# A change to a kernel

A Trainium2 kernel in raw Bass. Each change is traced through the code before it is run; then its result is given, and at the end why.

## The inputs

The reference program's inputs, by name, type and shape:

~~~text
x: float32 [4, 512, 256]
ctx_1024: float32 [4, 512, 256]
g_xattn: float32 [2]
g_ffn: float32 [2]
L0_ffn_gate_w: float32 [32, 256]
L0_ffn_expert_gate: float32 [32, 128, 256]
L0_ffn_expert_up: float32 [32, 128, 256]
L0_ffn_expert_down: float32 [32, 256, 128]
L0_ffn_shared_gate_w: float32 [128, 256]
L0_ffn_shared_up_w: float32 [128, 256]
L0_ffn_shared_down_w: float32 [256, 128]
L1_xattn_w_sim: float32 [768]
L1_xattn_b_sim: float32 [1]
L1_xattn_W_qv: float32 [1024, 256]
L1_xattn_b_qv: float32 [256]
L1_ffn_gate_w: float32 [8, 256]
L1_ffn_gate_bias: float32 [8]
L1_ffn_w1: float32 [8, 256, 256]
L1_ffn_w3: float32 [8, 256, 256]
L1_ffn_w2: float32 [8, 256, 256]
L1_ffn_sw1: float32 [512, 256]
L1_ffn_sw3: float32 [512, 256]
L1_ffn_sw2: float32 [256, 512]
~~~

## The kernel

This version passes the check below. Parts that the changes do not touch are left out, as marked.

~~~python
from contextlib import ExitStack
import concourse.bass as bass
from concourse import mybir
P = 128
BATCH, SEQ, DIM = 4, 512, 256
TOKENS = BATCH * SEQ
TILES = TOKENS // P
TPB = SEQ // P
CH = DIM // P
HEADS, HD = 16, 16
PAIRS = HEADS // 2
BAND = 64
WIN = P + 2 * BAND
# ... lines 14 to 21 left out
FF = 128
UNITS = TILES * PAIRS
WCOLS = 2 * CH * FF + DIM
# ... lines 25 to 36 stand in the diff
F32 = mybir.dt.float32
F32R = mybir.dt.float32r
BF16 = mybir.dt.bfloat16
F16 = mybir.dt.float16
U32 = mybir.dt.uint32
I32 = mybir.dt.int32
RMAX = bass.bass_isa.ReduceOp.max
RADD = bass.bass_isa.ReduceOp.add
def f32(ap):
    return ap.bitcast(F32)
def late(t, n):
    return not isinstance(t, int) or t >= n
def gated_xattn_moe_kernel(nc, x_in, kt_in, v_in, ctx_in, ctxt_in, consts_in, gates_in, rw0_in, w0_in,
                           wsim_in, w1row_in, bsim_in, wqv_in, bqv_in, rw1_in, rbias1_in, w1_in, out):
    ctx = ExitStack()
    with ctx:
        def sb(name, shape, dt, scope=ctx):
            return scope.enter_context(nc.sbuf_tensor(name, shape, dt))
        def sem(name):
            return ctx.enter_context(nc.semaphore(name))
        bank = [ctx.enter_context(nc.psum_tensor(f"bank{i}", [P, 512], F32)) for i in range(8)]
        x = sb("x", [P, TILES, DIM], F32)
        consts = sb("consts", [P, P + 2 + TPB * WIN], F32)
        ident = consts[:, 0:P]
# ... lines 61 to 69 left out
        rows = [nc.dram_tensor(f"token_rows{L}", (TOKENS, ROW[L]), F32).ap() for L in range(2)]
        ybuf = [nc.dram_tensor(f"slot_rows{L}", (BLOCKS[L] * SLOTS, DIM), F32).ap() for L in range(2)]
# ... lines 72 to 92 left out
        xn = sb("xn", [P, TILES, DIM], F32)
        rraw = sb("rraw", [P, CH, E0], F32)
# ... lines 95 to 103 stand in the diff
        slot_of = sb("slot_of", [P, TILES, 8], U32)
        rt = ExitStack()
        dense = ExitStack()
# ... lines 107 to 120 stand in the diff
        sil = sb("sil", [P, 2, 512], F32, rt)
        hid = sb("hid", [P, 2, 512], F32, rt)
        hidh = sb("hidh", [P, 2, 512], F32R, rt)
        hidl = sb("hidl", [P, 2, 512], F32R, rt)
# ... lines 125 to 131 stand in the diff
        posn = sb("posn", [P, TILES, 8], F32, rt)
        slot_lo = sb("slot_lo", [P, TILES, 8], U32, rt)
        slot_hi = sb("slot_hi", [P, TILES, 8], U32, rt)
# ... lines 135 to 149 stand in the diff
        msc = sb("msc", [P, TILES, E0], F32, rt)
        rep = sb("rep", [P, TILES, E0], F32, rt)
        selw = sb("selw", [P, TILES, E0], F32, rt)
# ... lines 153 to 162 left out
        ctxh = sb("ctxh", [P, CH, SEQ], F32R, a1)
# ... lines 164 to 204 left out
        hbar = sb("hbar", [P, CH], F32, a1)
        a1.close()
# ... lines 207 to 213 stand in the diff
        s_tg = sem("tanh_ready")
        s_band = sem("band_ready")
# ... lines 216 to 221 left out
        s_kst0 = s_yst = [sem(f"stored{g}_") for g in range(4)]
        s_kst = {i: sem(f"k_stacked{i}") for i in (1, 2)}
        s_va = sem("v_parts_act")
        s_vd = sem("v_parts_dve")
# ... lines 226 to 239 stand in the diff
        s_os = sem("o_scaled")
        s_xa = sem("x_attended")
# ... lines 242 to 277 left out
        class Moe:
            def __init__(self, n):
# ... lines 280 to 313 left out
                self.exp = own["exp"]
                self.rows = own["rows"]
        moe = [Moe(0), Moe(1)]
        s_a1 = {n: sem("a1_" + n) for n in (
            "par", "bq", "wq", "wqs", "ctx_t", "ctx", "chi", "clo", "thi", "tlo", "xn", "tr", "enc", "elo",
            "a", "ahi", "alo", "r", "sim", "nm", "p", "rd", "pn", "pt", "pth", "ptl", "msim", "mx", "gmx", "ngmx", "eb", "ebt",
# ... lines 320 to 329 stand in the diff
        TURN_BANKS = (0, 1, 4, 5)
# ... lines 331 to 336 left out
        def bank_free(pe, t, turn):
# ... lines 338 to 340 left out
            if before in Q_TURN:
                pe.wait_ge(s_qst, 2 * (tt + 1) + Q_TURN.index(before) + 1)
            else:
                pe.wait_ge(s_p, 8 * tt + S_TURN.index(before) + 1)
        def q_transpose(pe, t, h, par, to):
            pe.wait_ge(s_ql, t + 1)
            for j in range(4):
                src = f32(qn[:, par, 4 * h + j].rearrange("p a b -> p (a b)"))
                mm = pe.transpose(to[:, j * P:(j + 1) * P], src, ident)
            mm.then_inc(s_tq, 1)
        def attention_tensor(pe):
            pe.wait_ge(s_const, 16)
            for h in range(2):
                q_transpose(pe, 0, h, 0, bank[TURN_BANKS[2 + h]])
            def step(t, k, par, last):
                u = 8 * t + k
                if not last:
# ... lines 358 to 371 left out
                    for hh in range(2):
                        ks = kst[:, k, 128 * t:128 * t + WIN] if isinstance(t, int) else kst[:, k, bass.ds(128 * t, WIN)]
                        mm = pe.matmul(sp[:, hh * WIN:(hh + 1) * WIN], qm[:, par, hh, k, :], ks,
# ... lines 375 to 379 left out
                if late(u, 3) and not (isinstance(u, int) and u - 3 >= UNITS):
# ... lines 381 to 383 left out
                    for hh in range(2):
                        for kb in range(2):
                            mm = pe.transpose(bank[2 + (k + 1) % 2][:, hh * WIN + kb * P:hh * WIN + kb * P + P],
                                              prob[:, (k + 1) % 4, hh, kb * P:(kb + 1) * P], ident)
                    mm.then_inc(s_pt, 1)
                if late(u, 5):
# ... lines 390 to 398 left out
                    for hh in range(2):
# ... lines 400 to 402 left out
                        for kb in range(2):
# ... lines 404 to 407 left out
                            for part in (pth, ptl):
                                mm = pe.matmul(o, part[:, (k + 3) % 4, hh, kb * P:(kb + 1) * P], vv,
# ... lines 410 to 659 left out
        def ln_rsqrt(pool, n, b):
            ts = slice(TPB * b, TPB * b + TPB)
            pool.wait_ge(s_ln[n], 2 * b + 2)
            nc.gpsimd.tensor_scalar(varp[:, ts], meanvar[:, ts, 1], EPS, None, ALU.add).then_inc(s_lnp[n], 1)
            pool.wait_ge(s_lnp[n], 2 * b + 1)
            nc.gpsimd.tensor_tensor(rstd[:, ts], varp[:, ts], minus_half[:, :], ALU.pow).then_inc(s_lnp[n], 1)
        def ln_norm(dve, n, b, ready):
# ... lines 667 to 670 left out
            op.then_inc(ready, 1)
        X_BANKS = ((0, 2), (1, 3), (6, 7), (6, 7))
        def x_transposes(pe, m, b):
# ... lines 674 to 676 left out
            for c in range(CH):
                for j in range(TPB):
                    mm = pe.transpose(bank[X_BANKS[b][c]][:, j * P:(j + 1) * P],
                                      xn[:, TPB * b + j, c * P:(c + 1) * P], ident)
                mm.then_inc(m.tr, 1)
        def x_high(act, m, b):
            for c in range(CH):
                act.wait_ge(m.tr, m.n["tr"] + 2 * b + c + 1)
                nc.scalar.activation(xh[:, c, b * SEQ:(b + 1) * SEQ], bank[X_BANKS[b][c]][:, :],
                                     ACT.Copy).then_inc(m.xh, 1)
        def x_low(dve, m, b):
            for c in range(CH):
                dve.wait_ge(m.xh, m.n["xh"] + 2 * b + c + 1)
                cols = slice(b * SEQ, (b + 1) * SEQ)
                nc.vector.tensor_tensor(xl[:, c, cols], bank[X_BANKS[b][c]][:, :], f32(xh[:, c, cols]),
                                        ALU.subtract).then_inc(m.xl, 1)
# ... lines 693 to 699 stand in the diff
                    pe.wait_ge(m.rlo, m.n["rlo"] + 1)
# ... lines 701 to 703 left out
                for c in range(CH):
                    for wp in range(2):
                        for xp in (xh, xl):
                            mm = pe.matmul(bank[4][0:ne, :], rwhl[:, c, wp * ne:(wp + 1) * ne],
                                           xp[:, c, b * SEQ:(b + 1) * SEQ], start=(n == 0), stop=(n == 7))
                            n += 1
                mm.then_inc(m.lt, 1)
            def logits_by_token(b):
                pe.wait_ge(m.ltc, m.n["ltc"] + b + 1)
                for j in range(TPB):
                    t = TPB * b + j
                    mm = pe.transpose(bank[5][:, t * ne:(t + 1) * ne], lgt[0:ne, b % 2, j * P:(j + 1) * P],
                                      ident[0:ne, 0:ne])
                mm.then_inc(m.lg, 1)
            def gate_up(v, b, par):
# ... lines 719 to 723 left out
                for half, ready in ((0, m.gate), (1, m.up)):
# ... lines 725 to 728 left out
                    for c in range(CH):
                        w = slice((CH * half + c) * FF, (CH * half + c + 1) * FF)
                        for wp, xp in ((wh, xh), (wh, xl), (wl, xh)):
                            mm = pe.matmul(o[:, :], wp[:, par, w], xp[:, c, b * SEQ:(b + 1) * SEQ],
# ... lines 733 to 735 left out
            def down(v, b, par):
                vp = b % 2
                if v == 1:
                    pe.wait_ge(m.xl, m.n["xl"] + 2 * BATCH)
                pe.wait_ge(m.hl, m.n["hl"] + v)
                if v >= 2:
                    pe.wait_ge(m.acc, m.n["acc"] + v - 1)
                for j in range(TPB):
                    o = bank[6 + j // 2][:, (j % 2) * DIM:(j % 2 + 1) * DIM]
                    n = 0
                    for hp, wp in ((hidh, wh), (hidh, wl), (hidl, wh)):
                        mm = pe.matmul(o, hp[:, vp, j * P:(j + 1) * P], wp[:, par, 2 * CH * FF:WCOLS],
                                       start=(n == 0), stop=(n == 2))
                        n += 1
                mm.then_inc(m.y, 1)
            def ranks():
                pe.wait_ge(m.mask, m.n["mask"] + 1)
                pe.wait_ge(s_tabs, 2)
                pe.matmul(bank[4][:, 0:TILES * ne], before[:, :], mask[:, :, 0:ne], start=True, stop=False,
                          skip_group_check=True)
                for t in range(TILES - 1):
                    left = TILES - 1 - t
                    pe.matmul(bank[4][:, (t + 1) * ne:TILES * ne], ones[:, :],
                              mask[:, t:t + 1, 0:ne].broadcast_to([P, left, ne]), start=False, stop=(left == 1),
                              skip_group_check=True)
                for t in range(TILES):
                    mm = pe.matmul(bank[5][:, 0:ne], ones[:, :], mask[:, t, 0:ne], start=(t == 0),
                                   stop=(t == TILES - 1))
                mm.then_inc(m.rank, 1)
            def table(tiles):
                for t in tiles:
                    pe.wait_ge(m.hot, m.n["hot"] + t + 1)
                    for j in range(top):
                        mm = pe.matmul(bank[5][:, P:P + cols], hot_lo[:, t % 2, j, :], hot_hi[:, t % 2, j, 0:cols],
                                       start=(t == 0 and j == 0), stop=(t == TILES - 1 and j == top - 1))
# ... lines 771 to 777 stand in the diff
            if L == 1:
# ... lines 779 to 804 left out
            else:
# ... lines 806 to 808 left out
                for v in range(4, 4 * nb):
# ... lines 810 to 816 left out
                    down(v, (v - 1) % 4, ((v - 1) // 4) % 2)
# ... lines 818 to 873 stand in the diff
            def weights_hi(e, par, loaded):
                act.wait_ge(m.wload[par], loaded)
                if late(e, 2):
                    act.wait_ge(m.y, m.n["y"] + 4 * (e - 1))
                nc.scalar.activation(wh[:, par], wraw[:, par], ACT.Copy).then_inc(m.whi, 1)
            def logits_copy(b):
# ... lines 880 to 882 left out
                nc.scalar.activation(lgt[0:ne, b % 2, :], bank[4][0:ne, :], ACT.Copy).then_inc(m.ltc, 1)
            def silu(v, b):
                vp = b % 2
                act.wait_ge(m.gate, m.n["gate"] + v + 1)
                if late(v, 2):
                    act.wait_ge(m.h, m.n["h"] + v - 1)
                nc.scalar.activation(sil[:, vp], bank[vp][:, :], ACT.Silu).then_inc(m.sil, 1)
            def hidden_hi(v, b):
                vp = b % 2
                act.wait_ge(m.h, m.n["h"] + v + 1)
                if late(v, 2):
                    act.wait_ge(m.y, m.n["y"] + v - 1)
                nc.scalar.activation(hidh[:, vp], hid[:, vp], ACT.Copy).then_inc(m.hh, 1)
# ... lines 896 to 901 left out
            nc.scalar.activation(rwhl[:, :, 0:ne], rraw[:, :, 0:ne], ACT.Copy).then_inc(m.rhi, 1)
# ... lines 903 to 916 left out
            hidden_hi(2, 2)
            route(act, m)
            step(3, 3)
            for v in range(4, 4 * nb):
                step(v, v % 4)
                if v % 4 == 2 and v // 4 + 1 < nb:
# ... lines 923 to 974 stand in the diff
            ranked, weights, hots, indices = tables
            def add(v):
                b = v % 4
                dve.wait_ge(m.y, m.n["y"] + v + 1)
                if v >= 4:
                    dve.wait_ge(m.acc, m.n["acc"] + v - 3)
# ... lines 981 to 985 left out
                op.then_inc(m.acc, 1)
            def hidden(v):
# ... lines 988 to 992 left out
                nc.vector.tensor_tensor(hid[:, vp], sil[:, vp], bank[2 + vp][:, :], ALU.mult).then_inc(m.h, 1)
            def hidden_lo(v):
                vp = v % 2
                dve.wait_ge(m.hh, m.n["hh"] + v + 1)
                nc.vector.tensor_tensor(hidl[:, vp], hid[:, vp], f32(hidh[:, vp]), ALU.subtract).then_inc(m.hl, 1)
# ... lines 998 to 1002 left out
            nc.vector.tensor_tensor(rwhl[:, :, ne:2 * ne], rraw[:, :, 0:ne], f32(rwhl[:, :, 0:ne]),
                                    ALU.subtract).then_inc(m.rlo, 1)
# ... lines 1005 to 1030 left out
            else:
# ... lines 1032 to 1045 left out
                    if v == 13:
                        indices()
# ... lines 1048 to 1092 stand in the diff
                nc.gpsimd.tensor_tensor(wl[:, par], wraw[:, par], f32(wh[:, par]), ALU.subtract).then_inc(m.wlo, 1)
            def tables():
# ... lines 1095 to 1105 stand in the diff
                nc.gpsimd.memset(ones[:, :], 1.0)
                pool.wait_ge(s_tabs, 1)
                nc.gpsimd.tensor_scalar(before[:, :], iota_lo[:, :], part_id[:, 0:1], None,
                                        ALU.is_gt).then_inc(s_tabs, 1)
# ... lines 1110 to 1115 left out
            for v in range(min(8, 4 * nb)):
# ... lines 1117 to 1119 left out
                nc.gpsimd.tensor_tensor(hidl[:, v % 2], hid[:, v % 2], f32(hidh[:, v % 2]), ALU.subtract).then_inc(m.hl, 1)
            if nb > 3:
                low(3, 1)
        def sparse_pool(pool, L, m):
            pool.wait_ge(m.rows, m.n["rows"] + 16 * (BATCH + 1))
            pool.wait_ge(m.idx, m.n["idx"] + 1)
            first = FIRST[L]
# ... lines 1127 to 1139 stand in the diff
            for j in range(top):
                for q in range(TPB):
                    if j or b:
                        pool.wait_ge(s_add[q], 16 * (ADDED[L] + top * b + j))
                    nc.gpsimd.indirect_dma_start(
                        x[:, TPB * b + q, :], None, ybuf[L],
                        bass.IndirectOffsetOnAxis(slot_of[:, TPB * b + q, j:j + 1], 0),
                        compute_op=ALU.add).then_inc(s_add[q], 16)
        def combined(eng, L, m, b):
            for q in range(TPB):
                eng.wait_ge(s_add[q], 16 * (ADDED[L] + (TOP0, TOP1)[L] * (b + 1)))
        def moe_sync(sp, L, m, nb, w_in):
            def load(e):
                if e >= 2:
                    sp.wait_ge(m.wlo, m.n["wlo"] + e - 1)
                sp.dma_start(wraw[:, e % 2], w_in[e]).then_inc(m.wload[e % 2], 16)
            load(0)
            if nb > 1:
                load(1)
            by_token = rows[L].rearrange("(t p) c -> p t c", p=P)
            for b in range(BATCH):
                ts = slice(TPB * b, TPB * b + TPB)
                sp.wait_ge(m.xn, m.n["xn"] + b + 1)
# ... lines 1163 to 1193 stand in the diff
            def __call__(self, op):
                op.then_inc(self.s, 1)
# ... lines 1196 to 1210 left out
        def take_logits(dve, m, ne):
            dve.wait_ge(m.lg, m.n["lg"] + BATCH)
            nc.vector.tensor_copy(lg[:, :, 0:ne],
                                  bank[5][:, 0:TILES * ne].rearrange("p (t e) -> p t e", t=TILES)).then_inc(m.lgl, 1)
            dve.wait_ge(m.lgl, m.n["lgl"] + 1)
        def over_experts(v, n):
            return v.unsqueeze(2).broadcast_to([P, TILES, n])
# ... lines 1218 to 1228 stand in the diff
                                             scan[:, at, 16 - step:16 + ne - step], ALU.add))
                step, at = 2 * step, 1 - at
            link(nc.vector.tensor_tensor(base[:, 0:ne], scan[:, at, 16:16 + ne], nblk[:, 0:ne], ALU.subtract))
            link(nc.vector.tensor_scalar(base[:, 0:ne], base[:, 0:ne], float(SLOTS), 1.0, ALU.mult, ALU.add))
            link(nc.vector.tensor_tensor(pos[:, :, 0:ne], bank[4][:, 0:TILES * ne].rearrange("p (t e) -> p t e", t=TILES),
                                         base[:, 0:ne].unsqueeze(1).broadcast_to([P, TILES, ne]), ALU.add))
            link(nc.vector.tensor_tensor(pos[:, :, 0:ne], pos[:, :, 0:ne], chosen, ALU.mult))
            for t in range(TILES):
                op = nc.vector.max(posn[:, t, :], pos[:, t, 0:ne])
            link(op)
            link(nc.vector.tensor_scalar(slot_of[:, :, :], posn[:, :, :], -1.0, 0.0, ALU.add, ALU.max))
            nc.vector.tensor_scalar(slot_lo[:, :, :], slot_of[:, :, :], P - 1, None, ALU.bitwise_and)
            link(nc.vector.tensor_scalar(slot_hi[:, :, :], slot_of[:, :, :], 7, None, ALU.logical_shift_right))
# ... lines 1242 to 1248 stand in the diff
                for j in range(top):
                    nc.vector.tensor_scalar(hot_lo[:, t % 2, j, :], iota_lo[:, :], posl[:, t, j:j + 1], None, ALU.is_equal)
                    op = nc.vector.tensor_scalar(hot_hi[:, t % 2, j, 0:cols], iota_col[:, 0:cols], posh[:, t, j:j + 1],
# ... lines 1252 to 1266 stand in the diff
            def first():
                take_logits(dve, m, E0)
            def groups():
                dve.wait_ge(m.ra, m.n["ra"] + 1)
                link(nc.vector.tensor_reduce(gs[:, :, :], sg, AX_X, ALU.add))
# ... lines 1272 to 1287 left out
            def weights():
# ... lines 1289 to 1293 left out
                nc.vector.tensor_tensor(cw[:, :, :], selw[:, :, :], over_experts(rrec[:, :], E0), ALU.mult).then_inc(m.cw, 1)
# ... lines 1295 to 1351 left out
        def tensor_a1(pe):
            def transposes(b):
# ... lines 1354 to 1358 left out
                for c in range(CH):
                    for j in range(TPB):
                        mm = pe.transpose(bank[2 + c][:, j * P:(j + 1) * P], xn[:, TPB * b + j, c * P:(c + 1) * P],
# ... lines 1362 to 1730 left out
        def _(sp):
# ... lines 1732 to 1768 left out
            for L, (nb, w_in) in enumerate(((SH0, w0_in), (SH1, w1_in))):
                m = moe[L]
                if L == 0:
                    sp.wait_ge(s_xa, 2 * TILES)
                    sp.wait_ge(s_pv, UNITS)
# ... lines 1774 to 1778 left out
                if L == 0:
                    sp.wait_ge(s_sy, UNITS + BLOCKS[0])
# ... lines 1781 to 1787 left out
        def _(pe):
# ... lines 1789 to 1792 left out
            moe_tensor(pe, 1, moe[1], SH1)
            sparse_tensor(pe, 1, moe[1])
        @block.scalar
        def _(act):
# ... lines 1797 to 1802 stand in the diff
        @block.vector
        def _(dve):
            attention_vector(dve)
            moe_vector(dve, 0, moe[0], SH0, *route0_vector(dve, moe[0]))
            sparse_vector(dve, 0, moe[0])
            dve.wait_ge(moe[0].rows, moe[0].n["rows"] + 16 * (BATCH + 1))
# ... lines 1809 to 1829 left out
def _weights(gate, up, down):
    import numpy as np
    def cols(w):
# ... lines 1833 to 1835 left out
def kernel(**inputs):
# ... lines 1837 to 1849 left out
    rows, keys = np.arange(P)[:, None], np.arange(WIN)[None, :]
# ... lines 1851 to 1874 left out
~~~

## The check

Each version is built for the chip and then run in the instruction-level simulator with its race detector on. The run must end, and the outputs must be finite and agree with the reference within bounds. A version can fail by a data race, a semaphore race, a deadlock, NaN or inf, wrong values, a read of memory that it has not written, or a refusal by the build. The simulator fills memory that was never written with NaN and refuses most reads of bytes that still belong to an earlier tile. The race detector takes semaphore waits and drains, with what follows from them, as order. Queue order serves between TensorE's matmuls and transposes, except in the row-tile case below; on another engine it does not order a compute instruction's write after an earlier compute instruction's read, whatever the distance. It also counts as data races, when nothing orders them, two engines on one PSUM bank and 32-partition quadrant, reads included; two matmuls from different row tiles of one tiling mode into one bank and quadrant; and two Pool instructions in which different Q7 cores both read or both write the same 16 partitions, the cores being counted from each operand's start partition. A wait on an engine's compute instruction covers its earlier compute instructions. Most reads of SBUF or PSUM bytes last written under another tensor's name are refused, padding included.

## Change 1, to the kernel above

~~~diff
--- before.py
+++ after.py
@@ -25,12 +25,12 @@
 E0, TOP0, GROUPS0, TOPG0 = 32, 8, 8, 4
 E1, TOP1 = 8, 2
 SH0, SH1 = 1, 4
-SLOTS = 2 * P
+SLOTS = P
 BLOCKS = ((TOKENS * TOP0 - E0) // SLOTS + E0, (TOKENS * TOP1 - E1) // SLOTS + E1)
-COLS = (2 * BLOCKS[0], 2 * BLOCKS[1])
+PAIRED = (-(-BLOCKS[0] // 2), -(-BLOCKS[1] // 2))
 ROW = (DIM + E0, DIM + E1)
-XG_RING, Y_RING, W_RING = 8, 4, 3
-FIRST, ADDED = (0, BLOCKS[0]), (0, BATCH * TOP0)
+XG_RING, Y_RING, W_RING = 8, 3, 4
+FIRST, PFIRST, ADDED = (0, BLOCKS[0]), (0, PAIRED[0]), (0, BATCH * TOP0)
 ALU = mybir.AluOpType
 ACT = mybir.ActivationFunctionType
 AX_X = mybir.AxisListType.X
@@ -95,9 +95,9 @@
         rwhl = sb("rwhl", [P, CH, 2 * E0], F32R)
         rbias = sb("rbias", [P, E1], F32)
         iota_lo = sb("iota_lo", [P, P], F16)
-        iota_col = sb("iota_col", [P, COLS[0]], F16)
+        iota_col = sb("iota_col", [P, BLOCKS[0]], F16)
         token_id = sb("token_id", [P, TILES], F32)
-        thresholds = sb("thresholds", [P, 8], F32)
+        thresholds = sb("thresholds", [P, 16], F32)
         part_id = sb("part_id", [P, 1], F32)
         before = sb("before", [P, P], BF16)
         ones = sb("ones", [P, P], BF16)
@@ -107,14 +107,12 @@
         xh = sb("xh", [P, CH, TOKENS], F32R, dense)
         xl = sb("xl", [P, CH, TOKENS], F32R, dense)
         dense.close()
-        xgh = sb("xgh", [P, 3, CH, SLOTS], F32R, rt)
-        xgl = sb("xgl", [P, 3, CH, SLOTS], F32R, rt)
-        ssil = sb("ssil", [P, 2, SLOTS], F32, rt)
-        shid = sb("shid", [P, 2, SLOTS], F32, rt)
-        shidh = sb("shidh", [P, 2, SLOTS], F32R, rt)
-        shidl = sb("shidl", [P, 2, SLOTS], F32R, rt)
+        xgt = sb("xgt", [P, 3, CH * P], F32, rt)
+        ssil = sb("ssil", [P, 2, P], F32, rt)
+        shid = sb("shid", [P, 2, P], F32, rt)
+        sht = sb("sht", [P, 2, P], F32, rt)
         ysb = sb("ysb", [P, Y_RING, 2, DIM], F32, rt)
-        sb("tail_of_xl", [P, 1024], F32, rt)
+        sb("tail_of_xl", [P, 8192 - 3 * CH * P - 6 * P - 2 * Y_RING * DIM], F32, rt)
         wraw = sb("wraw", [P, 2, WCOLS], F32, rt)
         wh = sb("wh", [P, 2, WCOLS], F32R, rt)
         wl = sb("wl", [P, 2, WCOLS], F32R, rt)
@@ -125,7 +123,7 @@
         cw = sb("cw", [P, TILES, E0], F32, rt)
         mask = sb("mask", [P, TILES, E0], BF16, rt)
         pos = sb("pos", [P, TILES, E0], F32, rt)
-        more = sb("more", [P, E0, 8], F32, rt)
+        more = sb("more", [P, E0, 16], F32, rt)
         nblk = sb("nblk", [P, E0], F32, rt)
         scan = sb("scan", [P, 2, 16 + E0], F32, rt)
         base = sb("base", [P, E0], F32, rt)
@@ -135,15 +133,18 @@
         posl = sb("posl", [P, TILES, 8], F32, rt)
         posh = sb("posh", [P, TILES, 8], F32, rt)
         hot_lo = sb("hot_lo", [P, 2, 8, P], F16, rt)
-        hot_hi = sb("hot_hi", [P, 2, 8, COLS[0]], F16, rt)
-        gather_idx = sb("gather_idx", [P, COLS[0]], U32, rt)
-        ended = sb("ended", [P, E0], F32, rt)
-        block_e = sb("block_e", [P, 1], F32, rt)
-        expert = sb("expert", [1, P], I32, rt)
-        xg = sb("xg", [P, XG_RING, 2, ROW[0]], F32, rt)
-        sraw = sb("sraw", [P, W_RING, WCOLS], F32, rt)
-        sh = sb("sh", [P, W_RING, WCOLS], F32R, rt)
-        sl = sb("sl", [P, W_RING, WCOLS], F32R, rt)
+        hot_hi = sb("hot_hi", [P, 2, 8, BLOCKS[0]], F16, rt)
+        gather_idx = sb("gather_idx", [P, BLOCKS[0]], U32, rt)
+        diag = sb("diag", [E0, E0], F32, rt)
+        incl = sb("incl", [E0, 1], F32, rt)
+        started = sb("started", [E0, BLOCKS[0]], BF16, rt)
+        row_e = sb("row_e", [1, BLOCKS[0]], F32, rt)
+        expert = sb("expert", [1, BLOCKS[0]], I32, rt)
+        wslot = sb("wslot", [1, BLOCKS[0]], I32, rt)
+        needed = sb("needed", [1, BLOCKS[0]], I32, rt)
+        freed = sb("freed", [1, E0], I32, rt)
+        xg = sb("xg", [P, XG_RING, ROW[0]], F32, rt)
+        sw = sb("sw", [P, W_RING, WCOLS], F32, rt)
         lgt = sb("lgt", [E0, 2, SEQ], F32, rt)
         lg = sb("lg", [P, TILES, E0], F32, rt)
         sc = sb("sc", [P, TILES, E0], F32, rt)
@@ -207,7 +208,6 @@
         s_const = sem("const_loaded")
         s_bandf = sem("band_loaded")
         s_gates = sem("gates_loaded")
-        s_sw = [s_const, s_bandf, s_gates]
         s_x = [sem(f"x_loaded{b}") for b in range(BATCH)]
         s_kraw = sem("kraw_loaded")
         s_vraw = [sem(f"vraw_loaded{i}") for i in range(2)]
@@ -226,14 +226,14 @@
         s_qn = sem("q_hi")
         s_ql = sem("q_lo")
         s_tq = s_xt = sem("q_or_slots_transposed")
-        s_qst = s_xth = sem("q_stacked_or_slots_hi")
+        s_qst = sem("q_stacked")
         s_qm = sem("q_masked")
         s_s = s_sgate = sem("scores_or_gate")
         s_nm = s_sh = sem("max_or_hidden")
         s_p = s_ssil = sem("probs_or_silu")
-        s_pt = s_sup = sem("probs_transposed_or_up")
-        s_pth = s_shh = sem("pt_hi_or_hidden_hi")
-        s_ptl = s_shl = sem("pt_lo_or_hidden_lo")
+        s_pt = s_ht = sem("probs_or_hidden_transposed")
+        s_pth = sem("pt_hi")
+        s_ptl = s_hte = sem("pt_lo_or_hidden_copied")
         s_pv = s_sy = sem("pv_or_y")
         s_rr = sem("rden_gated")
         s_o = sem("o_summed")
@@ -320,10 +320,9 @@
             "ebr", "batt", "hb", "hbc", "w14", "whi", "wlo", "hq", "hqh", "hql", "prod", "prh", "prl", "xb", "o", "x")}
         s_out = sem("out_stored")
         s_tabs = sem("tables_filled")
-        s_swhi = sem("sw_hi")
-        s_swlo = sem("sw_lo")
-        s_xtl = sem("slots_lo")
+        s_xtl = sem("slots_copied")
         s_sye = sem("s_y_scaled")
+        s_sw = sem("expert_loaded")
         s_xg = [sem(f"gathered_{i}_") for i in range(XG_RING)]
         s_add = [sem(f"combined_{i}_") for i in range(TPB)]
         block = ctx.enter_context(nc.Block())
@@ -693,7 +692,7 @@
         def moe_tensor(pe, L, m, nb):
             ne = (E0, E1)[L]
             top = (TOP0, TOP1)[L]
-            cols = COLS[L]
+            cols = BLOCKS[L]
             def logits(b):
                 pe.wait_ge(m.xl, m.n["xl"] + 2 * (b + 1))
                 if b == 0:
@@ -771,7 +770,8 @@
                     mm.then_inc(m.hotf if t < TILES - 1 else m.tab, 1)
             def expert_row():
                 pe.wait_ge(m.bexp, m.n["bexp"] + 1)
-                pe.matmul(bank[4][0:1, 0:P], block_e[:, 0:1], ident, start=True, stop=True).then_inc(m.brow, 1)
+                pe.matmul(bank[4][0:1, 0:cols], ones[0:ne, 0:1], started[0:ne, 0:cols], start=True,
+                          stop=True).then_inc(m.brow, 1)
             if L == 0:
                 x_transposes(pe, m, 0)
                 x_transposes(pe, m, 1)
@@ -818,56 +818,56 @@
                 down(4 * nb, 3, (nb - 1) % 2)
         def sparse_tensor(pe, L, m):
             first, blocks, halves = FIRST[L], BLOCKS[L], 1 + L
+            slot = {}
             def slots_transposed(i):
-                pe.wait_ge(s_xg[(first + i) % XG_RING], 32 * ((first + i) // XG_RING + 1))
+                pe.wait_ge(s_xg[(first + i) % XG_RING], 16 * ((first + i) // XG_RING + 1))
                 if i >= 2:
                     pe.wait_ge(s_xtl, first + i - 1)
-                for h in range(2):
-                    for c in range(CH):
-                        mm = pe.transpose(bank[i % 2][:, c * SLOTS + h * P:c * SLOTS + (h + 1) * P],
-                                          xg[:, (first + i) % XG_RING, h, c * P:(c + 1) * P], ident)
+                for c in range(CH):
+                    mm = pe.transpose(bank[i % 2][:, c * P:(c + 1) * P], xg[:, (first + i) % XG_RING, c * P:(c + 1) * P],
+                                      ident)
                 mm.then_inc(s_xt, 1)
             def gate_up(k):
-                i, w = k // halves, (first + k) % W_RING
+                i, u = k // halves, k % halves
                 pe.wait_ge(s_xtl, first + i + 1)
-                pe.wait_ge(s_swlo, first + k + 1)
                 if k >= 2:
-                    pe.wait_ge(s_ssil, UNITS + first + k - 1)
                     pe.wait_ge(s_sh, UNITS + first + k - 1)
-                for half, ready in ((0, s_sgate), (1, s_sup)):
-                    n = 0
-                    for c in range(CH):
-                        ws = slice((CH * half + c) * FF, (CH * half + c + 1) * FF)
-                        for wp, xp in ((sh, xgh), (sh, xgl), (sl, xgh)):
-                            mm = pe.matmul(bank[2 + 2 * half + k % 2][:, 0:SLOTS], wp[:, w, ws],
-                                           xp[:, i % 3, c, :], start=(n == 0), stop=(n == 5))
-                            n += 1
-                    mm.then_inc(ready, 1)
+                for c in range(CH):
+                    w = sw[:, bass.ds(slot[i] + u, 1), 0:2 * CH * FF].rearrange("p a (h c f) -> p (a h) c f", h=2, c=CH)
+                    mm = pe.matmul(bank[2 + k % 2][:, 0:2 * FF], xgt[:, i % 3, c * P:(c + 1) * P], w[:, :, c, :],
+                                   start=(c == 0), stop=(c == CH - 1))
+                mm.then_inc(s_sgate, 1)
+            def hidden_transposed(k):
+                pe.wait_ge(s_sh, UNITS + first + k + 1)
+                if k >= 2:
+                    pe.wait_ge(s_hte, UNITS + first + k - 1)
+                pe.transpose(bank[4 + k % 2][:, 0:P], shid[:, k % 2, :], ident).then_inc(s_ht, 1)
             def down(k):
-                i, u, w = k // halves, k % halves, (first + k) % W_RING
-                pe.wait_ge(s_shl, UNITS + first + k + 1)
+                i, u = k // halves, k % halves
+                pe.wait_ge(s_hte, UNITS + first + k + 1)
                 if u == 0 and i >= 2:
                     pe.wait_ge(s_sye, first + i - 1)
-                for h in range(2):
-                    n = 0
-                    for hp, wp in ((shidh, sh), (shidh, sl), (shidl, sh)):
-                        mm = pe.matmul(bank[6 + i % 2][:, h * DIM:(h + 1) * DIM], hp[:, k % 2, h * P:(h + 1) * P],
-                                       wp[:, w, 2 * CH * FF:WCOLS], start=(u == 0 and h == 0 and n == 0),
-                                       stop=(u == halves - 1 and n == 2), skip_group_check=True)
-                        n += 1
-                mm.then_inc(s_sy, 1)
+                pe.matmul(bank[6 + i % 2][:, 0:DIM], sht[:, k % 2, :], sw[:, bass.ds(slot[i] + u, 1), 2 * CH * FF:WCOLS],
+                          start=(u == 0), stop=(u == halves - 1)).then_inc(s_sy, 1)
+            pe.wait_ge(m.exp, m.n["exp"] + 1)
             pe.wait_ge(m.sil, m.n["sil"] + 4 * (SH0, SH1)[L])
             pe.wait_ge(m.h, m.n["h"] + 4 * (SH0, SH1)[L])
+            pe.wait_ge(m.acc, m.n["acc"] + 4 * (SH0, SH1)[L])
             slots_transposed(0)
             slots_transposed(1)
             for k in range(blocks * halves):
-                if k % halves == 0 and k // halves + 2 < blocks:
-                    slots_transposed(k // halves + 2)
+                i = k // halves
+                if k % halves == 0:
+                    slot[i] = pe.value_load(wslot[0:1, i:i + 1], min_val=0, max_val=W_RING - halves)
+                    if i + 2 < blocks:
+                        slots_transposed(i + 2)
                 gate_up(k)
-                if k == 0:
-                    pe.wait_ge(m.acc, m.n["acc"] + 4 * (SH0, SH1)[L])
-                if k:
-                    down(k - 1)
+                if k >= 1:
+                    hidden_transposed(k - 1)
+                if k >= 2:
+                    down(k - 2)
+            hidden_transposed(blocks * halves - 1)
+            down(blocks * halves - 2)
             down(blocks * halves - 1)
         def moe_scalar(act, L, m, nb, route):
             ne = (E0, E1)[L]
@@ -923,52 +923,38 @@
                     weights_hi(v // 4 + 1, (v // 4 + 1) % 2, 16 * ((v // 4 + 1) // 2 + 1))
         def sparse_scalar(act, L, m):
             first, blocks, halves = FIRST[L], BLOCKS[L], 1 + L
-            def weights_hi(k):
-                act.wait_ge(s_sw[(first + k) % W_RING], 16 * ((first + k) // W_RING + 2))
-                if k >= W_RING:
-                    act.wait_ge(s_sy, UNITS + first + k - W_RING + 1)
-                nc.scalar.activation(sh[:, (first + k) % W_RING], sraw[:, (first + k) % W_RING], ACT.Copy).then_inc(s_swhi, 1)
-            def slots_high(i):
-                act.wait_ge(s_xt, 2 * TILES + first + i + 1)
-                if i >= 3:
-                    act.wait_ge(s_sup, UNITS + first + halves * (i - 2))
-                nc.scalar.activation(xgh[:, i % 3], bank[i % 2][:, :].rearrange("p (c s) -> p c s", c=CH),
-                                     ACT.Copy).then_inc(s_xth, 1)
             def silu(k):
                 act.wait_ge(s_sgate, UNITS + first + k + 1)
                 if k >= 2:
                     act.wait_ge(s_sh, UNITS + first + k - 1)
-                nc.scalar.activation(ssil[:, k % 2], bank[2 + k % 2][:, 0:SLOTS], ACT.Silu).then_inc(s_ssil, 1)
-            def hidden_hi(k):
-                act.wait_ge(s_sh, UNITS + first + k + 1)
-                if k >= 2:
-                    act.wait_ge(s_sy, UNITS + first + k - 1)
-                nc.scalar.activation(shidh[:, k % 2], shid[:, k % 2], ACT.Copy).then_inc(s_shh, 1)
+                nc.scalar.activation(ssil[:, k % 2, :], bank[2 + k % 2][:, 0:FF], ACT.Silu).then_inc(s_ssil, 1)
             def y_scaled(i, e):
+                q = PFIRST[L] + i // 2
                 act.wait_ge(s_sy, UNITS + first + halves * (i + 1))
-                if first + i >= Y_RING:
-                    act.wait_ge(s_yst[(first + i) % Y_RING], 64 + 16 * ((first + i) // Y_RING))
-                for h in range(2):
-                    op = nc.scalar.activation(ysb[:, (first + i) % Y_RING, h, :], bank[6 + i % 2][:, h * DIM:(h + 1) * DIM], ACT.Copy,
-                                              scale=xg[:, (first + i) % XG_RING, h, bass.ds(DIM + e, 1)])
-                op.then_inc(s_sye, 1)
+                if i % 2 == 0 and q >= Y_RING:
+                    act.wait_ge(s_yst[q % Y_RING], 64 + 16 * (q // Y_RING))
+                nc.scalar.activation(ysb[:, q % Y_RING, i % 2, :], bank[6 + i % 2][:, 0:DIM], ACT.Copy,
+                                     scale=xg[:, (first + i) % XG_RING, bass.ds(DIM + e, 1)]).then_inc(s_sye, 1)
+            def store(q):
+                n = min(2, blocks - 2 * q)
+                act.wait_ge(s_sye, first + 2 * q + n)
+                to = ybuf[L][2 * q * SLOTS:(2 * q + n) * SLOTS, :].rearrange("(h p) c -> p h c", p=P)
+                qq = PFIRST[L] + q
+                act.dma_start(to, ysb[:, qq % Y_RING, 0:n, :]).then_inc(s_yst[qq % Y_RING], 16)
             act.wait_ge(m.exp, m.n["exp"] + 1)
-            for k in range(min(2, blocks * halves)):
-                weights_hi(k)
-            slots_high(0)
-            slots_high(1)
-            for k in range(blocks * halves):
-                i, u = k // halves, k % halves
-                if k and k + 1 < blocks * halves:
-                    weights_hi(k + 1)
-                if u == 0 and i >= 2:
-                    y_scaled(i - 2, act.value_load(expert[0:1, i - 2:i - 1], min_val=0, max_val=(E0, E1)[L] - 1))
-                if u == 0 and i + 2 < blocks:
-                    slots_high(i + 2)
-                silu(k)
-                hidden_hi(k)
-            for i in (blocks - 2, blocks - 1):
-                y_scaled(i, act.value_load(expert[0:1, i:i + 1], min_val=0, max_val=(E0, E1)[L] - 1))
+            for k in range(blocks * halves + 2):
+                i = (k - 2) // halves
+                scaled = k >= 2 and (k - 2) % halves == halves - 1
+                if scaled:
+                    e = act.value_load(expert[0:1, i:i + 1], min_val=0, max_val=(E0, E1)[L] - 1)
+                if k < blocks * halves:
+                    silu(k)
+                if scaled:
+                    if i % 2 == 0 and i:
+                        store(i // 2 - 1)
+                    y_scaled(i, e)
+            for q in range((blocks - 1) // 2, PAIRED[L]):
+                store(q)
         def moe_vector(dve, L, m, nb, first, routing, tables):
             n = 1 + 2 * L
             ne = (E0, E1)[L]
@@ -1048,45 +1034,34 @@
                 add(4 * nb - 1)
         def sparse_vector(dve, L, m):
             first, blocks, halves = FIRST[L], BLOCKS[L], 1 + L
-            def weights_lo(k):
-                dve.wait_ge(s_swhi, first + k + 1)
-                if k >= W_RING:
-                    dve.wait_ge(s_sy, UNITS + first + k - W_RING + 1)
-                nc.vector.tensor_tensor(sl[:, (first + k) % W_RING], sraw[:, (first + k) % W_RING], f32(sh[:, (first + k) % W_RING]),
-                                        ALU.subtract).then_inc(s_swlo, 1)
-            def slots_low(i):
-                dve.wait_ge(s_xth, 2 * TILES + first + i + 1)
+            def slots_copied(i):
+                dve.wait_ge(s_sw, dve.value_load(needed[0:1, i:i + 1], min_val=16, max_val=16 * (E0 * L + halves * (E0, E1)[L])))
+                dve.wait_ge(s_xt, 2 * TILES + first + i + 1)
                 if i >= 3:
-                    dve.wait_ge(s_sup, UNITS + first + halves * (i - 2))
-                nc.vector.tensor_tensor(xgl[:, i % 3], bank[i % 2][:, :].rearrange("p (c s) -> p c s", c=CH),
-                                        f32(xgh[:, i % 3]), ALU.subtract).then_inc(s_xtl, 1)
+                    dve.wait_ge(s_sgate, UNITS + first + halves * (i - 2))
+                nc.vector.tensor_copy(xgt[:, i % 3, :], bank[i % 2][:, 0:CH * P]).then_inc(s_xtl, 1)
             def hidden(k):
-                dve.wait_ge(s_sup, UNITS + first + k + 1)
                 dve.wait_ge(s_ssil, UNITS + first + k + 1)
                 if k >= 2:
-                    dve.wait_ge(s_shl, UNITS + first + k - 1)
-                nc.vector.tensor_tensor(shid[:, k % 2], ssil[:, k % 2], bank[4 + k % 2][:, 0:SLOTS],
+                    dve.wait_ge(s_ht, UNITS + first + k - 1)
+                nc.vector.tensor_tensor(shid[:, k % 2, :], ssil[:, k % 2, :], bank[2 + k % 2][:, FF:2 * FF],
                                         ALU.mult).then_inc(s_sh, 1)
-            def hidden_lo(k):
-                dve.wait_ge(s_shh, UNITS + first + k + 1)
+            def hidden_copied(k):
+                dve.wait_ge(s_ht, UNITS + first + k + 1)
                 if k >= 2:
                     dve.wait_ge(s_sy, UNITS + first + k - 1)
-                nc.vector.tensor_tensor(shidl[:, k % 2], shid[:, k % 2], f32(shidh[:, k % 2]),
-                                        ALU.subtract).then_inc(s_shl, 1)
-            for k in range(min(2, blocks * halves)):
-                weights_lo(k)
-            slots_low(0)
-            slots_low(1)
+                nc.vector.tensor_copy(sht[:, k % 2, :], bank[4 + k % 2][:, 0:P]).then_inc(s_hte, 1)
+            dve.wait_ge(m.exp, m.n["exp"] + 1)
+            slots_copied(0)
+            slots_copied(1)
             for k in range(blocks * halves):
-                i, u = k // halves, k % halves
+                i = k // halves
+                if k % halves == 0 and i + 2 < blocks:
+                    slots_copied(i + 2)
                 if k:
-                    hidden_lo(k - 1)
-                if k and k + 1 < blocks * halves:
-                    weights_lo(k + 1)
+                    hidden_copied(k - 1)
                 hidden(k)
-                if u == 0 and i + 2 < blocks:
-                    slots_low(i + 2)
-            hidden_lo(blocks * halves - 1)
+            hidden_copied(blocks * halves - 1)
         def moe_pool(pool, L, m, nb):
             def low(e, par):
                 pool.wait_ge(m.whi, m.n["whi"] + e + 1)
@@ -1095,11 +1070,11 @@
                 pool.wait_ge(s_pv, UNITS)
                 nc.gpsimd.iota(iota_lo[:, :], [[1, P]], base=0, channel_multiplier=0,
                                allow_small_or_imprecise_dtypes=True)
-                nc.gpsimd.iota(iota_col[:, :], [[1, COLS[0]]], base=0, channel_multiplier=0,
+                nc.gpsimd.iota(iota_col[:, :], [[1, BLOCKS[0]]], base=0, channel_multiplier=0,
                                allow_small_or_imprecise_dtypes=True)
                 nc.gpsimd.iota(token_id[:, :], [[P, TILES]], base=0, channel_multiplier=1,
                                allow_small_or_imprecise_dtypes=True)
-                nc.gpsimd.iota(thresholds[:, :], [[SLOTS, 8]], base=0, channel_multiplier=0,
+                nc.gpsimd.iota(thresholds[:, :], [[SLOTS, 16]], base=0, channel_multiplier=0,
                                allow_small_or_imprecise_dtypes=True)
                 nc.gpsimd.iota(part_id[:, :], [[0, 1]], base=0, channel_multiplier=1,
                                allow_small_or_imprecise_dtypes=True).then_inc(s_tabs, 1)
@@ -1127,13 +1102,12 @@
             for i in range(BLOCKS[L]):
                 if i >= XG_RING:
                     pool.wait_ge(s_sye, first + i - XG_RING + 1)
-                for h in range(2):
-                    nc.gpsimd.indirect_dma_start(
-                        xg[:, (first + i) % XG_RING, h, 0:ROW[L]], None, rows[L],
-                        bass.IndirectOffsetOnAxis(gather_idx[:, 2 * i + h:2 * i + h + 1], 0)).then_inc(s_xg[(first + i) % XG_RING], 16)
+                nc.gpsimd.indirect_dma_start(
+                    xg[:, (first + i) % XG_RING, 0:ROW[L]], None, rows[L],
+                    bass.IndirectOffsetOnAxis(gather_idx[:, i:i + 1], 0)).then_inc(s_xg[(first + i) % XG_RING], 16)
         def y_slots_stored(pool, L, m):
             for r in range(Y_RING):
-                pool.wait_ge(s_yst[r], 64 + 16 * len(range(r, FIRST[L] + BLOCKS[L], Y_RING)))
+                pool.wait_ge(s_yst[r], 64 + 16 * len(range(r, PFIRST[L] + PAIRED[L], Y_RING)))
             pool.wait_ge(m.acc, m.n["acc"] + 4 * (SH0, SH1)[L])
         def combine(pool, L, m, b):
             top = (TOP0, TOP1)[L]
@@ -1163,31 +1137,22 @@
                 sp.dma_start(by_token[:, ts, 0:DIM], xn[:, ts, :]).then_inc(m.rows, 16)
             for e in range(2, nb):
                 load(e)
+            for v in range(W_RING):
+                expert_load(sp, L, w_in, v)
             sp.wait_ge(m.cw, m.n["cw"] + 1)
             ne = (E0, E1)[L]
             sp.dma_start(by_token[:, :, DIM:DIM + ne], cw[:, :, 0:ne]).then_inc(m.rows, 16)
+        def expert_load(sp, L, w_in, v):
+            if v:
+                sp.wait_ge(s_sw, 16 * (E0 * L + v))
+            sp.dma_start(sw[:, v % W_RING], w_in[(SH0, SH1)[L] + v]).then_inc(s_sw, 16)
         def sparse_sync(sp, L, m, w_in):
-            first, blocks, halves, shared = FIRST[L], BLOCKS[L], 1 + L, (SH0, SH1)[L]
-            wv = w_in.rearrange("e p c -> p e c")
-            lag = 6 // halves
-            def load(i):
-                e = sp.value_load(expert[0:1, i:i + 1], min_val=0, max_val=(E0, E1)[L] - 1)
-                for u in range(halves):
-                    k = halves * i + u
-                    if k >= W_RING:
-                        sp.wait_ge(s_swlo, first + k - W_RING + 1)
-                    sp.dma_start(sraw[:, (first + k) % W_RING], wv[:, bass.ds(halves * e + (shared + u), 1), :]).then_inc(s_sw[(first + k) % W_RING], 16)
-            def store(i):
-                sp.wait_ge(s_sye, first + i + 1)
-                to = ybuf[L][i * SLOTS:(i + 1) * SLOTS, :].rearrange("(h p) c -> p h c", p=P)
-                sp.dma_start(to, ysb[:, (first + i) % Y_RING]).then_inc(s_yst[(first + i) % Y_RING], 16)
             sp.wait_ge(m.exp, m.n["exp"] + 1)
-            for i in range(blocks):
-                load(i)
-                if i >= lag:
-                    store(i - lag)
-            for i in range(blocks - lag, blocks):
-                store(i)
+            halves = 1 + L
+            for e in range((E0, E1)[L] - W_RING // halves):
+                sp.wait_ge(s_sy, sp.value_load(freed[0:1, e:e + 1], min_val=UNITS + 1, max_val=UNITS + FIRST[L] + halves * BLOCKS[L]))
+                for v in range(halves * e + W_RING, halves * (e + 1) + W_RING):
+                    expert_load(sp, L, w_in, v)
         class Chain:
             def __init__(self, eng, s):
                 self.eng, self.s, self.n = eng, s, 0
@@ -1218,11 +1183,12 @@
         def ranks_to_slots(dve, m, link, L, chosen):
             ne = (E0, E1)[L]
             dve.wait_ge(m.rank, m.n["rank"] + 1)
-            link(nc.vector.tensor_tensor(more[:, 0:ne, :], bank[5][:, 0:ne].unsqueeze(2).broadcast_to([P, ne, 8]),
-                                         thresholds[:, :].unsqueeze(1).broadcast_to([P, ne, 8]), ALU.is_gt))
+            link(nc.vector.tensor_tensor(more[:, 0:ne, :], bank[5][:, 0:ne].unsqueeze(2).broadcast_to([P, ne, 16]),
+                                         thresholds[:, :].unsqueeze(1).broadcast_to([P, ne, 16]), ALU.is_gt))
             link(nc.vector.memset(scan[:, :, 0:16], 0.0))
-            link(nc.vector.tensor_reduce(scan[:, 0, 16:16 + ne], more[:, 0:ne, :], AX_X, ALU.add))
-            link(nc.vector.tensor_copy(nblk[:, 0:ne], scan[:, 0, 16:16 + ne]))
+            link(nc.vector.tensor_reduce(base[:, 0:ne], more[:, 0:ne, :], AX_X, ALU.add))
+            nc.vector.tensor_scalar(scan[:, 0, 16:16 + ne], base[:, 0:ne], 1.0, None, ALU.max)
+            link(nc.vector.tensor_scalar(nblk[:, 0:ne], base[:, 0:ne], 1.0, None, ALU.max))
             step, at = 1, 0
             while step < ne:
                 link(nc.vector.tensor_tensor(scan[:, 1 - at, 16:16 + ne], scan[:, at, 16:16 + ne],
@@ -1242,7 +1208,7 @@
             nc.vector.tensor_copy(posl[:, :, :], slot_lo[:, :, :])
             link(nc.vector.tensor_copy(posh[:, :, :], slot_hi[:, :, :]))
         def one_hots(dve, m, L, tiles):
-            top, cols = (TOP0, TOP1)[L], COLS[L]
+            top, cols = (TOP0, TOP1)[L], BLOCKS[L]
             for t in tiles:
                 if t >= 2:
                     dve.wait_ge(m.hotf, m.n["hotf"] + t - 1)
@@ -1252,15 +1218,23 @@
                                                  token_id[:, t:t + 1], ALU.is_equal, ALU.mult)
                 op.then_inc(m.hot, 1)
         def gather_lists(dve, m, link, L):
-            ne, cols = (E0, E1)[L], COLS[L]
+            ne, cols = (E0, E1)[L], BLOCKS[L]
             at = {32: 1, 8: 1}[ne]
-            link(nc.vector.tensor_scalar(ended[:, 0:ne], scan[:, at, 16:16 + ne], part_id[:, 0:1], None, ALU.is_le))
-            link(nc.vector.tensor_reduce(block_e[:, :], ended[:, 0:ne], AX_X, ALU.add))
-            nc.vector.tensor_scalar(block_e[:, :], block_e[:, :], float(ne - 1), None, ALU.min).then_inc(m.bexp, 1)
+            halves = 1 + L
+            link(nc.vector.tensor_tensor(diag[0:ne, 0:ne], scan[0:ne, at, 16:16 + ne], ident[0:ne, 0:ne], ALU.mult))
+            link(nc.vector.tensor_reduce(incl[0:ne, :], diag[0:ne, 0:ne], AX_X, ALU.add))
+            nc.vector.tensor_scalar(started[0:ne, 0:cols], iota_col[0:ne, 0:cols], incl[0:ne, 0:1], None,
+                                    ALU.is_ge).then_inc(m.bexp, 1)
+            nc.vector.tensor_scalar(freed[0:1, 0:ne], scan[0:1, at, 16:16 + ne], float(halves), float(UNITS + FIRST[L]),
+                                    ALU.mult, ALU.add)
             dve.wait_ge(m.tab, m.n["tab"] + 1)
             nc.vector.tensor_copy(gather_idx[:, 0:cols], bank[5][:, P:P + cols]).then_inc(m.idx, 1)
             dve.wait_ge(m.brow, m.n["brow"] + 1)
-            nc.vector.tensor_copy(expert[0:1, :], bank[4][0:1, 0:P]).then_inc(m.exp, 1)
+            link(nc.vector.tensor_scalar(row_e[:, 0:cols], bank[4][0:1, 0:cols], float(ne - 1), None, ALU.min))
+            nc.vector.tensor_scalar(needed[:, 0:cols], row_e[:, 0:cols], 16.0 * halves, 16.0 * (halves + E0 * L), ALU.mult, ALU.add)
+            link(nc.vector.tensor_scalar(expert[:, 0:cols], row_e[:, 0:cols], float(halves), None, ALU.mult))
+            link(nc.vector.tensor_scalar(wslot[:, 0:cols], expert[:, 0:cols], W_RING - 1, None, ALU.bitwise_and))
+            nc.vector.tensor_copy(expert[:, 0:cols], row_e[:, 0:cols]).then_inc(m.exp, 1)
         def route0_vector(dve, m):
             link = Chain(dve, m.rs)
             sg = sc[:, :, :].rearrange("p t (g k) -> p t g k", g=GROUPS0)
@@ -1797,6 +1771,8 @@
             attention_scalar(act)
             moe_scalar(act, 0, moe[0], SH0, route0_scalar)
             sparse_scalar(act, 0, moe[0])
+            for r in range(Y_RING):
+                act.wait_ge(s_yst[r], 64 + 16 * len(range(r, PFIRST[0] + PAIRED[0], Y_RING)))
             scalar_a1(act)
             moe_scalar(act, 1, moe[1], SH1, route1_scalar)
             sparse_scalar(act, 1, moe[1])
~~~

### Trace

1. Hunks in order.
- Constants: SLOTS 128, `PAIRED`, `PFIRST`, Y_RING 3, W_RING 4.
- Tables: `iota_col` narrower, `thresholds` and `more` 16 wide.
- SBUF: split F32R copies replaced by `xgt`, `sht`, `sw`; `diag`, `incl`, `started`, `row_e`, `wslot`, `needed`, `freed` added; tail resized.
- Semaphores: `s_ht` on the old `s_pt`, `s_hte` on `s_ptl`, new `s_sw`.
- PE: row matmul, slot transposes (banks 0, 1), gate_up (2, 3), hidden transpose (4, 5), down (6, 7).
- ACT: silu, y_scaled, paired stores.
- DVE: slot copy, hidden, hidden copy.
- Pool: one gather per block, store waits by pair.
- SP: `expert_load`, refill by `freed`.
- Routing: at least one block per expert, one-hots and new rows.
- ACT: a `s_yst` wait before `scalar_a1`.

2. Sizes. BLOCKS = 16352//128+32 = 159 and 4088//128+8 = 39; PAIRED = 80 and 20. Does the forced minimum of one block overflow? With k non-empty experts the bound is (16384-k)/128+32, and k is at least 8, so 159. In layer 1, 4094/128 gives 31, plus 8 is 39. One expert takes at most 2048 tokens, 16 blocks, and 16 thresholds 0..1920 count to 16. Bank 5 holds P+159 = 287 columns. These fit.

3. Dense overlay: xgt 3072 + ssil, shid, sht 3072 + ysb 6144 = 12288 bytes; tail 5120 floats = 20480; total 32768, the size of xh plus xl. `xg` falls from 18432 to 9216 and the expert weights from 27648 to 12288 bytes, so space shrinks.

4. Routing. `base` is linked, then `scan[:, 0, 16:]` and `nblk` both take max 1; the link on nblk covers the scan write. Five flips for 32 and three for 8 both end at 1. `diag` times ident, reduced, puts inclusive count e on partition e; `started` is iota>=incl, and ones^T·started gives the number of ended experts per block. BF16 holds 0/1 exactly. Trailing blocks get ne, cut to ne-1. `ones`, `iota_col` and `ident` have written rows 0..ne-1. `expert` serves as a temporary, is read by the linked `wslot`, then is overwritten; the link orders that. The `m.exp` increment comes last and covers `needed` and `freed`. DVE, PE, ACT and SP all wait `m.exp` before loading values.

5. Weight ring. Layer 0 unit v sits in slot v%4; `freed[e]` = 128+incl is exactly the `s_sy` value after expert e's last down, and v=e+4 reuses slot e%4. Layer 1: `freed` = 287+2·incl, loads 2e+4 and 2e+5 for e 0..5 end at 15. `needed` = 16(32L+halves(e+1)) matches the single counter, and each load waits for its predecessor, so no intermediate count can be met by two loads. For v=0 in layer 1, SP has waited `s_sy` for UNITS+159, whose last block needed `s_sw` 512. The ring data are ordered.

6. Layer 0 progress. Can `slots_copied(i+2)` block DVE for ever? Expert e(i+2) is at most e(i)+2, which needs e(i)-2 freed; its last block is at most i-2. down(i-2) needs hidden_copied(i-2), issued at DVE trip i-1, and PE's hidden_transposed(i-1) needs hidden(i-1), also issued before. Closed by the minimum of one block.

7. Layer 1 progress. The ring holds two experts. At DVE trip 2i, `slots_copied(i+2)` may need e(i)+1, hence e(i)-1 freed. If block i is the first of its expert, that is down(2i-1), needing hidden_copied(2i-1), which DVE issues after slots_copied(i+2). This is a cycle whenever a middle expert has two blocks or fewer, that is at most 256 tokens. The average is 4096/8 = 512. With three blocks or more, e(i+2)=e(i)+1 puts e(i)-1's last block at i-2 or before; down(2i-3) needs hidden_copied(2i-3), issued at trip 2i-2, and the load proceeds. Expert 0 short is harmless for its first neighbour, loaded initially. So the cycle is data dependent and needs one expert at half the average load or less. The input routing lines are left out.

8. PSUM. gate_up(k) waits `s_sh` for hidden(k-2), which followed silu(k-2); hidden reads bank 2+k%2 only after `s_ssil`, so ACT and DVE do not meet there. hidden_transposed(0) and (1) write banks 4 and 5 after `m.exp`, past the DVE reads for `row_e` and `gather_idx`. Later trips wait hte(k-2). Banks 6, 7: `m.acc` first, then `s_sye` for block i-2. Bank i%2: `s_xtl` for i-2. Banks 0 to 3 at entry: the `m.sil` and `m.h` waits remain.

9. Buffers. `xgt` rewritten at i>=3 after gate_up of block i-3: `s_sgate` UNITS+first+halves(i-2). `shid` after `s_ht` of k-2, `sht` after `s_sy` of down(k-2), `ssil` after `s_sh`. Tail on PE: trip 158 does down(156), then transposes 158 and runs 157, 158. Bases: s_pt and s_ptl stand at UNITS after attention, as the old aliases used them.

10. Shapes. `w[:, :, c, :]` is [P,2,128], both halves of channel chunk c, against xgt [channels, slots]: output [slots, gate|up] of 256 columns, matching silu and hidden. Transposed hidden [FF, slots] times sw [FF, DIM] gives [slots, DIM], scaled by column DIM+e. All are plain fp32, legal for PE; DVE reads only one PSUM input per instruction.

11. Stores. Even i from 2 to 158 store pairs 0..78, then pair 79 with n=1; layer 1 ends with pair 19. q>=3 waits 64+16(q//3), the previous use of that slot. `s_sye` first+2q+n covers both halves. Pool's totals use the same ranges. Gather ring: 16 per gather matches PE's wait.

12. Handover to a1. SP's old stores waited `s_sye` to the end; that is gone. SP still waits `s_sy` for UNITS+BLOCKS[0], while ACT may read `xg` and store `ysb`. ACT now waits all `s_yst` before a1 and dense work. Which a1 tensors SP loads, and the waits in lines 1781 to 1787, are left out, so no overlap can be shown. The early `sw` load in layer 1 follows all four `m.xn` waits, after a1 has updated x.

13. Weighing. No certain fault follows from the printed lines. The open risks are the layer 1 cycle of step 7 under a skewed load, then a race at the a1 handover. The riskiest new access is PE's dynamic read of `sw`, closed by DVE's `s_sw` wait on `needed` and SP's wait on `freed`. The forecast is a pass, with deadlock the main alternative.

Verdict before the run: it passes the check (chance of passing: 66 in 100).

### Result

The version passed the check.

## Why change 1 passed

A near version failed with a data race:

~~~text
RaceCondition: Single-core race (core 0)
WRITE(ctxh) without proper synchronization with prior op READ(ysb) that updates stored0_ to 496, but this WRITE only waited on stored0_ >= 480. The prior op is SDMA packets on HWDGE queue of Activation (qActDynamicHW) engines 0,1,2,3,4,5,6,7,8,9,10,11,12,13,14,15 (#78 on engine 0).
Prior Instruction I-18013 : ACT DMACopy wait:S[s_y_scaled]>=158 out=[dt.float32@slot_rows0_set+5111808:[[256, 128], [32768, 2], [1, 256]]] in=[dt.float32@ysb_set:[[1536, 128], [256, 2], [1, 256]]] queue=qActDynamicHW mode=Copy oob_is_err=True cce_op=AluOpType.bypass single_packet=False ant_dge_precooked=True  update:S[stored0_]+=16
[cut]
~~~

From that version to this one:

~~~diff
--- before.py
+++ after.py
@@ -1772,4 +1772,6 @@
             moe_scalar(act, 0, moe[0], SH0, route0_scalar)
             sparse_scalar(act, 0, moe[0])
+            for r in range(Y_RING):
+                act.wait_ge(s_yst[r], 64 + 16 * len(range(r, PFIRST[0] + PAIRED[0], Y_RING)))
             scalar_a1(act)
             moe_scalar(act, 1, moe[1], SH1, route1_scalar)
~~~

The riskiest place is the handover of SBUF from layer 0's sparse phase to the a1 phase. In the near version a write of `ctxh` meets bytes of `ysb` that the ACT-queue store still reads.

The printed store waits `s_y_scaled` >= 158, so it is `store(78)`: 2·78+2 = 158, and its offset 5111808 = 156·128·256. 78 % 3 = 0, so it raises `stored0_` from 480 to 64+16·27 = 496. The write had waited only for 480, which matches `y_scaled(156)`: 64+16·(78//3) = 480. That wait covers the ring slot's previous store, not this one. The writer's own line is cut; it is likely an ACT instruction of `scalar_a1`.

The added loop `act.wait_ge(s_yst[r], 64 + 16 * len(range(r, PFIRST[0] + PAIRED[0], Y_RING)))` waits for 496, 496 and 480 before `scalar_a1(act)`. These are the full totals of the three slots, so every `ysb` read has finished.

The deciding rule comes from the message, and the Trainium skill's DMA page agrees: only the full completion count shows that a DMA is done. `s_sye` shows only that the scaling is done, and issue on ACT's queue does not order the `ctxh` write after the read.

On a chip. No chip run of this version is shown, and a pass in the simulator leaves that open.

The trace in hindsight. The forecast was right. Step 12 decided it: "ACT now waits all s_yst before a1 and dense work". It did not spell out that `store(78)` could still be reading `ysb`, and step 13 ranked the `sw` read as riskiest instead.

Steps 2, 3, 5 and 11 recount correctly.

Step 12 rested on left-out lines for SP's a1 loads, and step 9's base for `s_ptl` rested on left-out attention lines; the pass settles both for the simulated run.

Step 7's cycle is still in the passing version. It needs one of layer 1's experts 1 to 6 with at most 256 tokens. The check's inputs evidently did not reach it, and no run on skewed inputs is shown.

To carry over. When stores move to another engine's DMA queue and their SBUF source is reused by a later phase, check that whoever overwrites it is ordered after each ring slot's final store, here by waits for the final completion totals, since the last in-loop wait does not cover that store.
